# A change to a kernel

A Trainium2 kernel in raw Bass for eight cores. Each change is traced through the code before it is run; then its result is given, and at the end why.

## The inputs

From the reference program:

~~~python
kernel_name = 'mk_conv_preact_d1_conv_nchw192_9b1ea6'
_drawn_inputs = setup_inputs
def setup_inputs(seed: int = 0):
    np.random.seed(seed)
    _w = jnp.asarray
    def _rec_inputs():
        import jax
        import jax.numpy as jnp
        _gk = jax.random.key(seed)
        x = -0.0002221 + 1 * jax.random.normal(jax.random.fold_in(_gk, 1), (2, 192, 256, 256), jnp.float32)
        return x
    x = _rec_inputs()
    def _L0_conv_setup():
        import jax, jax.numpy as jnp
        import numpy as np
        DIM = 192
        HEADS = 8
        EPS = 1e-12
        def _l2norm(t):
            n = jnp.sqrt(jnp.sum(t * t, axis=-1, keepdims=True))
            return t / jnp.maximum(n, EPS)
        key = jax.random.key(seed)
        k1, k2, k3, k4 = jax.random.split(key, 4)
        b, c, h, w = (2, DIM, 256, 256)
        x = jax.random.normal(k1, (b, c, h, w), dtype=jnp.float32)
        qkv_w = jax.random.normal(k2, (3 * c, c), dtype=jnp.float32) * (1.0 / np.sqrt(c))
        dw_w = jax.random.normal(k3, (3 * c, 1, 3, 3), dtype=jnp.float32) * (1.0 / 3.0)
        proj_w = jax.random.normal(k4, (c, c), dtype=jnp.float32) * (1.0 / np.sqrt(c))
        temperature = jnp.ones((HEADS, 1, 1), dtype=jnp.float32)
        return {'x': x, 'qkv_w': qkv_w, 'dw_w': dw_w, 'proj_w': proj_w, 'temperature': temperature}
    _L0_conv_all = _L0_conv_setup()
    _L0_conv_in = {k: v for k, v in _L0_conv_all.items() if k in ('qkv_w', 'dw_w', 'proj_w', 'temperature', )}
    del _L0_conv_all
    return {
        "x": x,
        "L0_conv_qkv_w": _L0_conv_in["qkv_w"],
        "L0_conv_dw_w": _L0_conv_in["dw_w"],
        "L0_conv_proj_w": _L0_conv_in["proj_w"],
        "L0_conv_temperature": _L0_conv_in["temperature"],
    }
def setup_inputs(seed=0):
    import zlib
    import numpy as np
    out = dict(_drawn_inputs(seed))
    spreads = {'L0_conv_temperature': (1.0, 0.2)}
    factors = {}
    for name, (base, spread) in spreads.items():
        noise = np.random.default_rng([zlib.crc32(name.encode()), seed]).standard_normal(out[name].shape)
        drawn = base * np.exp(spread * noise) if base else spread * noise
        out[name] = jnp.asarray(drawn.astype(out[name].dtype))
    for name, factor in factors.items():
        out[name] = (out[name] * factor).astype(out[name].dtype)
    return out
~~~

## The kernel

This version passes the check below. Parts that the changes do not touch are left out, as marked.

~~~python
from contextlib import ExitStack
import numpy as np
from concourse import mybir
ALU = mybir.AluOpType
ACT = mybir.ActivationFunctionType
F32 = mybir.dt.float32
AX_X = mybir.AxisListType.X
CORES = 8
P = 128
BATCH, C, H, W = 2, 192, 256, 256
HEADS, HC = 8, 24
CHUNKS = 8
ROWS1 = H // CHUNKS
ROW_GROUPS, CHUNK_GROUPS = 2, 2
ROWS2 = ROWS1 // ROW_GROUPS
OWN = CHUNKS // CHUNK_GROUPS
REST = C - P
SETS1, SETS2 = ROWS1 + 2, ROWS2 + 2
# ... lines 19 to 22 left out
EXTRA = GROUP - HC
OUT_COLS = W + W // 2
LATE_HEADS = [6, 7, 4, 5]
HALF_HEADS = {"rest": [6, 7, 6, 7], "extra": [4, 5, 4, 5]}
GROUPS = 32
GN_EPS, NORM_EPS = 1e-5, 1e-12
BN = 512
GN_ROWS = 16
GN_CHUNK = GN_ROWS * W
# ... lines 32 to 37 stand in the diff
DMA = 16
TAPS = [(dy, dx) for dy in range(3) for dx in range(3)]
LAST = len(TAPS) - 1
CHUNK_HALVES, ROW_PAIRS = "own chunks, others", "even rows, odd rows"
TILES = {"k0": (8, C, None), "q0": (4, 0, None), "k_rest": (4, C + P, CHUNK_HALVES), "q_rest": (4, P, ROW_PAIRS),
         "v0": (8, 2 * C, None), "v_rest": (4, 2 * C + P, CHUNK_HALVES)}
NAMES = list(TILES)
SLOTS = {name: n for name, (n, _, _) in TILES.items()}
STAGE1, STAGE2 = NAMES[:4], NAMES[4:]
FIRST_SLOT = {name: sum(SLOTS[m] for m in NAMES[:i]) for i, name in enumerate(NAMES)}
ALL_SLOTS = sum(SLOTS.values())
QK_SLOTS = sum(SLOTS[m] for m in STAGE1)
USED_BY = {"k0": "v0", "q0": "v_rest"}
# ... lines 51 to 58 stand in the diff
    return tap_count(m, ROWS2 - 1, k) + half * (len(TAPS) - products(m, ROWS2 - 1))
def made(m, r, n):
    return sum(products(m, i) for i in range(r)) + n + 1
def added(m, r, n):
    return sum(products(m, i) - 1 for i in range(r) if products(m, i)) + n
U_RING = {"k0": 4, "q0": 4, "k_rest": 4, "q_rest": 2}
def u_schedule():
    def fills(g):
        tiles = STAGE2 if g >= SETS1 else ["q_rest"] + DVE_TILES if g % 2 else DVE_TILES
# ... lines 68 to 79 stand in the diff
    for r in range(ROWS1 + 1):
        if r:
            order += [(m, r - 1, j) for m in DVE_TILES for j in range(SLOTS[m] // 2)]
            if r % 2:
                order += [("row_pair", r - 1, 1)] + [("q_rest", r - 1, j) for j in range(2)]
        if r < ROWS1:
            if r % 2 == 0:
                order += [("row_pair", r, 0)]
            if r == 2:
                order += [("bias", 0, 0)]
    return order
def late_schedule():
    order = [("attn", 0, j) for j in range(4)]
# ... lines 93 to 98 stand in the diff
def attended_in(r):
    if r < 2:
        return []
    return [r - 2] if r < CAUGHT_UP else [r - 2, r - 1] if r == CAUGHT_UP else [r - 1]
def parted(r, fills):
    return [fills] if r == 2 else [fills[n:n + 2] for n in range(0, len(fills), 2)]
def conv_preact_core(nc, x_img, x_k, x_v, x_own, w_qkv_t, taps_in, proj_in, temperature, ident_in, group_avg_in, group_sel_in,
                     edge_mask_in, out):
# ... lines 107 to 112 stand in the diff
        return u_index[g, tile, SLOTS[tile] // 2 - 1] + 1
    def set_count(g):
        return max(n for f, n in u_index.items() if f[0] == g or f[:2] == (g + 1, "q_rest")) + 1
    def first_set(tile):
        return 0 if tile in STAGE1 else SETS1
    k_norms = nc.dram_tensor("k_norms", [C, CHUNKS], F32).ap()
    q_norms = nc.dram_tensor("q_norms", [C, OWN], F32).ap()
    with ExitStack() as ctx:
        nc.disable_value_cache = True
        ctx.enter_context(nc.allow_non_contiguous_dma("norms of a few KB are permuted"))
        def sb(name, shape, dt=F32):
            return ctx.enter_context(nc.sbuf_tensor(name, shape, dt))
        def sem(name):
            return ctx.enter_context(nc.semaphore(name))
# ... lines 127 to 131 left out
        gn = sb("gn", [P, 16])
# ... lines 133 to 144 left out
        conv_mem = sb("conv_mem", [P, 36, W])
        group_avg = conv_mem[:, 34, 0:P]
# ... lines 147 to 152 left out
        product_mem = sb("product_mem", [P, 16, W])
# ... lines 154 to 158 left out
        result_slots = result[:, :, :, :].rearrange("p q s w -> p (q s w)").rearrange("p (s w) -> p s w", w=W)
        conv = {"k0": two(0, 8) + [result_slots[:, 0:8]], "q0": two(16, 4) + [result_slots[:, 8:12]],
                "k_rest": two(24, 4) + [logits_mem[:, 0:4 * W].rearrange("p (s w) -> p s w", w=W)],
                "q_rest": [conv_mem[:, 32:36]] * 3,
                "v0": two(0, 8) + [conv_mem[:, 24:32], qk_mem[:, 2 * HEADS * W:].rearrange("p (s w) -> p s w", s=8)],
# ... lines 164 to 169 stand in the diff
            return conv[m][(r - 1) % 4] if r else conv[RING_OF[m]][(ROWS1 + r) % 3]
        k_t = qk_mem[:, 0:2 * C * CHUNKS].rearrange("p (x c s) -> p x c s", x=2, s=CHUNKS)
# ... lines 172 to 177 stand in the diff
        at_half = {"rest": at[:, CHUNKS:CHUNKS + OWN], "extra": at[:, CHUNKS + OWN:]}
        attended = [qk_mem[:, n * HEADS * W:(n + 1) * HEADS * W].rearrange("p (b w) -> p b w", b=4) for n in range(2)]
        proj = u_mem[:, u_start["k_rest"]:u_start["k_rest"] + HEADS * C].rearrange("p (h o) -> p h o", h=HEADS)
        v_extra = [u_mem[:, a:a + OWN * W].rearrange("p (s w) -> p s w", w=W)
                   for a in (u_start["k_rest"] + HEADS * C, u_start["k_rest"] + HEADS * C + OWN * W)]
        psum = ctx.enter_context(nc.psum_tensor("psum", [P, 8, BANK], F32))
        def small_bank(f):
            return psum[:, 2 + small_index[f] % 2, :]
        def late_bank(f):
            if f[:2] == ("projected", LAST_ROW) and f[2] >= 2:
                return psum[:, f[2] - 2, :]
            return psum[:, 2 + late_index[f] % LATE_BANKS, :]
# ... lines 190 to 196 stand in the diff
        product_made = {m: sem(f"product_made_{m}") for m in PRODUCTS}
        product_added = {m: sem(f"product_added_{m}") for m in PRODUCTS}
        taps_done = {m: sem(f"taps_done_{m}") for m in NAMES}
        small_ready, small_evac = sem("small_ready"), sem("small_evac")
        squared = sem("squared")
        scores_done = sem("scores_done")
        sums_ready, roots_ready, norms_ready, norm_step = sem("sums_ready"), sem("roots_ready"), sem("norms_ready"), sem("norm_step")
        norms_stored, scales_loaded = sem("norms_stored"), sem("scales_loaded")
        logits_ready, max_ready, exps_ready, soft_step, attn_ready = (sem("logits_ready"), sem("max_ready"), sem("exps_ready"),
                                                                     sem("soft_step"), sem("attn_ready"))
        proj_loaded, at_zeroed, attn_transposed = sem("proj_loaded"), sem("at_zeroed"), sem("attn_transposed")
        extra_copied, last_copied = [sem("extra_copied0"), sem("extra_copied1")], sem("last_copied")
        half_attended, attended_made, projected, late_evac = (sem("half_attended"), sem("attended_made"), sem("projected"),
                                                              sem("late_evac"))
        input_copied = sem("input_copied")
        out_stored = [sem("out_stored0"), sem("out_stored1")]
# ... lines 213 to 215 left out
        def used(engine, m, r):
            engine.wait_ge(small_ready, small_index[m, r, SLOTS[m] // 2 - 1 if m != "q_rest" else 1] + 1)
            engine.wait_ge(squared, squared_at[m, r, SLOTS[m] // 4 - 1])
        block = ctx.enter_context(nc.Block())
        @block.sync
        def _(sp):
            x_gn = x_img.rearrange("c h w -> (c h) w").rearrange("(p r) w -> p r w", p=P)
            def gn_load(k):
                r, n = GN_PARTS[k]
                sp.dma_start(gn_in[k % GN_RING][:, 0:n * W], x_gn[:, r:r + n, :]).then_inc(gn_loaded[k % GN_RING], DMA)
            def load_set(g):
                if g >= 2:
                    sp.wait_ge(u_ready, set_count(g - 2))
                source, t = (x_k, g) if g < SETS1 else (x_v, g - SETS1)
                sp.dma_start(x_ring[:, g % 2, :, :], source[:, t, :, :]).then_inc(x_loaded[g % 2], DMA)
            for k in range(GN_RING):
                gn_load(k)
            for k in range(GN_RING, len(GN_PARTS)):
                sp.wait_ge(gn_read, k - GN_RING + 1)
                gn_load(k)
            for tile, source in ((group_avg[:, :], group_avg_in), (group_sel[:, :, :], group_sel_in),
                                 (w_main[:, :], w_qkv_t[0:P, :]), (w_rest[0:REST, :], w_qkv_t[P:C, :]),
# ... lines 238 to 247 stand in the diff
                load_set(g)
                if g % 2 and 5 <= g < 5 + 2 * ROWS2:
                    copy_input((g - 5) // 2)
            def load_proj():
                sp.wait_ge(taps_done["k_rest"], tap_count("k_rest", ROWS1 - 1, LAST))
                sp.dma_start(proj, proj_in).then_inc(proj_loaded, DMA)
            v0_extra = [((GROUP * j + HC, OWN * half), REST * half + (EXTRA * j if j < 3 else GROUP)) for half in range(2) for j in range(4)]
            v_rest_extra = [((REST * half + GROUP * j + HC, 0), REST * half + GROUP + EXTRA * (j + 1)) for half in range(2) for j in range(2)]
            def copy_extra(r, tile, sources, copied, px=slice(0, W)):
                for rows, to in sources:
                    sp.dma_start(v_extra[r % 2][to:to + EXTRA, :, px],
                                 conv_of(tile, r)[rows[0]:rows[0] + EXTRA, rows[1]:rows[1] + OWN, px]).then_inc(copied, DMA)
            def gather_extra(r):
                if r >= 2:
                    sp.wait_ge(attended_made, 4 * (r - 1))
                sp.wait_ge(taps_done["v0"], tap_count("v0", r, LAST))
                copy_extra(r, "v0", v0_extra, extra_copied[r % 2])
                sp.wait_ge(taps_done["v_rest"], tap_count("v_rest", r, LAST))
# ... lines 266 to 269 left out
                    sp.wait_ge(taps_done["v0"], half_taps("v0", e, LAST))
                    copy_extra(LAST_ROW, "v0", v0_extra, copied, slice(P * e, P * (e + 1)))
                    sp.wait_ge(taps_done["v_rest"], half_taps("v_rest", e, LAST))
                    copy_extra(LAST_ROW, "v_rest", v_rest_extra, copied, slice(P * e, P * (e + 1)))
            def store_norms():
                sp.wait_ge(norms_ready, 1)
                inv = nrm[:, 3]
                at = FIRST_SLOT
# ... lines 278 to 282 left out
                sp.dma_start(q_norms[P:C, :], inv[0:REST, at["q_rest"]:at["q_rest"] + OWN]).then_inc(norms_stored, DMA)
                sp.wait_ge(norms_stored, 5 * DMA)
                sp.dma_start(row_scale[:, :], q_norms.rearrange("(h c) s -> (c s) h", h=HEADS)).then_inc(scales_loaded, DMA)
                sp.wait_ge(small_ready, small_index["row_pair", ROWS1 - 2, 1] + 1)
                sp.dma_start(u_mem[0:LQ, u_start["q_rest"]:u_start["q_rest"] + HEADS * LK],
                             k_norms.rearrange("(o c) s -> o (c s)", o=1).partition_broadcast(LQ)).then_inc(scales_loaded, DMA)
# ... lines 289 to 298 left out
            for q in range(2):
                sp.wait_ge(out_stored[q], DMA * ROWS2 // 2)
        @block.gpsimd
# ... lines 302 to 312 stand in the diff
                if r == 0:
                    pool.wait_ge(input_copied, DMA * ROWS2)
# ... lines 315 to 322 stand in the diff
                if r == 1:
                    pool.wait_ge(logits_ready, 1)
                    pool.memset(at, 0.0).then_inc(at_zeroed, 1)
# ... lines 326 to 329 left out
        def _(pe):
            pe.wait_ge(consts_loaded, CONSTS * DMA)
            pe.wait_ge(gn_dve, 1)
            pe.matmul(psum[:, 0, 0:2], group_avg[:, :], gn[:, 0:2], start=True, stop=True).then_inc(gn_pe, 1)
# ... lines 334 to 339 stand in the diff
                for i, m in enumerate(tiles, at):
                    n, col, halves = TILES[m]
                    rows, parts = (REST, 2) if halves else (P, 1)
                    for half in range(parts):
                        bias = bank[rows * half:rows * (half + 1), i:i + 1]
                        pe.matmul(bias, w_main[:, col:col + rows], gn_shift[:, 0:1], start=True, stop=False)
                        mm = pe.matmul(bias, w_rest[0:REST, col:col + rows], gn_shift[0:REST, 1:2], start=False, stop=True)
                return mm
            biases(STAGE1[:1], psum[:, 2, :]).then_inc(gn_pe, 1)
            seen = set()
            def first_conv(fills):
                for pair in (fills[n:n + 2] for n in range(0, len(fills), 2)):
                    last = []
                    for g, m, j in pair:
                        f = u_index[g, m, j]
# ... lines 355 to 364 stand in the diff
                            parts = [(bank[REST * half:REST * (half + 1)], REST, OWN * half + s, g) for half in range(2)]
                        elif halves == ROW_PAIRS:
                            parts = [(bank[REST * half:REST * (half + 1)], REST, s, g - 1 + half) for half in range(2)]
                        for to, width, s, x_set in parts:
                            pe.matmul(to, w_main[:, col:col + width], x_ring[:, x_set % 2, s:s + 3:2, :], start=True, stop=False)
                        last.append((parts, col))
                    for parts, col in last:
                        for to, width, s, x_set in parts:
                            rows, slot = slice(REST * (s % 2), REST * (s % 2 + 1)), CHUNKS + s // 2
                            mm = pe.matmul(to, w_rest[rows, col:col + width], x_ring[rows, x_set % 2, slot:slot + 2, :],
                                           start=False, stop=True)
                        mm.then_inc(u_ready, 1)
# ... lines 377 to 379 left out
            def convolve_row_pair(r, j):
# ... lines 381 to 385 left out
                for n in range(6):
                    ahead, dx = n // 3, n % 3
# ... lines 388 to 419 left out
            def by_pixels(r, fills):
# ... lines 421 to 429 left out
                first_conv(groups[4])
                if r % 2 == 0:
                    convolve_row_pair(r, 1)
                    to_pixels("q_rest", r, (0, 1))
# ... lines 434 to 442 stand in the diff
                    by_pixels(r - 1, step_fills1[r])
                else:
                    first_conv(step_fills1[0])
                if r == 0:
                    convolve_row_pair(r, 0)
                if r == 2:
                    free_small(("bias", 0, 0))
                    biases(STAGE2, small_bank(("bias", 0, 0))).then_inc(small_ready, 1)
# ... lines 451 to 453 left out
            def transpose_attn():
# ... lines 455 to 457 left out
                for j in range(4):
                    bank = late_bank(("attn", 0, j))
# ... lines 460 to 469 left out
            def attend_main(n):
                v0 = conv_of("v0", n)
# ... lines 472 to 480 left out
            def attend_half(n, phase):
# ... lines 482 to 487 left out
                for s in range(OWN):
                    for j in range(4):
                        part = "rest" if (j < 2) == (phase == 0) else "extra"
                        to = j if phase == 0 else (j + 2) % 4
# ... lines 492 to 496 left out
            def project(n):
                if n == 0:
                    pe.wait_ge(proj_loaded, DMA)
                order = [(h, j, half) for j in range(4) for half, h in enumerate((j, LATE_HEADS[j]))]
# ... lines 501 to 520 left out
            def attend_last(e):
                r, px, late = LAST_ROW, slice(P * e, P * (e + 1)), slice(W + P * e, W + P * (e + 1))
                v0, v_rest, extra = conv_of("v0", r), conv_of("v_rest", r), v_extra[r % 2]
                pe.wait_ge(taps_done["v0"], half_taps("v0", e, LAST))
# ... lines 525 to 530 left out
                pe.wait_ge(taps_done["v_rest"], half_taps("v_rest", e, LAST))
# ... lines 532 to 535 left out
                for phase in range(2):
                    if phase:
                        pe.wait_ge(half_attended, 4 * (r + 1 + e))
                    for s in range(OWN):
                        for j in range(4):
                            rest = (j < 2) == (phase == 0)
                            to = j if phase == 0 else (j + 2) % 4
# ... lines 543 to 547 left out
            def project_last(e):
                r = LAST_ROW
                order = [(h, j, half) for j in range(4) for half, h in enumerate((j, LATE_HEADS[j]))]
# ... lines 551 to 573 left out
            for r in range(1, ROWS2):
                parts = parted(r, step_fills2[r])
# ... lines 576 to 593 left out
        def _(act):
            def take_u(fills):
                for g, m, j in fills:
                    if g == SETS1 and j == 0:
                        act.wait_ge(bias_ready, 5)
                    if g == 0 and m == STAGE1[1] and j == 0:
                        act.wait_ge(bias_ready, 4)
                    f, t = u_index[g, m, j], g - first_set(m)
                    place = g % 4 if m != "q_rest" else g // 2 % 2
                    if j == 0 and g >= 4:
                        before = g - 4
                        if m == "q_rest":
                            act.wait_ge(small_ready, small_index["row_pair", before - 1, 1] + 1)
                        else:
                            tile, row, rows = (RING_OF[m], before, ROWS1) if before < SETS1 else (m, before - SETS1, ROWS2)
                            if row >= rows:
                                act.wait_ge(taps_done[tile], tap_count(tile, rows - 1, 5 if row == rows else LAST))
                            else:
                                if products(tile, row):
                                    act.wait_ge(product_made[tile], made(tile, row, products(tile, row) - 1))
                                row, k = (row - 1, 5) if products(tile, row) == 3 else (row, 2)
                                act.wait_ge(taps_done[tile], tap_count(tile, row, k))
# ... lines 616 to 622 stand in the diff
                        for s in range(2):
                            slot = FIRST_SLOT[m] + s0 + 2 * s
                            ins = act.activation(rows[:, s], bank[:, s], ACT.Identity, bias=edge_bias[:, edge, slot:slot + 1])
                    else:
                        i = NAMES.index(m)
                        ins = act.activation(rows, bank, ACT.Identity, bias=u_bias[:, i:i + 1])
                    ins.then_inc(u_evac, 1)
            def take_pixels(m, r, fills):
                for j in fills:
# ... lines 632 to 634 left out
                    if m == "k0":
                        to = k_t[:, j // 2, 0:P, 4 * (j % 2):4 * (j % 2 + 1)]
                    elif m == "k_rest":
                        to = k_t[:, j, P:C, :].rearrange("p c (e s) -> p c e s", e=2)
                    elif m == "q0":
                        to = q_t[:, r % 2, j, 0:P, :]
                    else:
                        to = q_t[:, :, j, P:C, :]
                    if m == "k_rest":
                        bank = small_bank(f).rearrange("p (s e c) -> p c e s", s=OWN, e=2)
                    elif m == "q_rest":
                        bank = small_bank(f).rearrange("p (s q c) -> p q c s", s=OWN, q=2)
                    else:
                        bank = small_bank(f).rearrange("p (s c) -> p c s", s=to.shape[2])
# ... lines 649 to 657 left out
            def square(m, r):
                if m in DVE_TILES:
                    act.wait_ge(taps_done[m], tap_count(m, r, LAST))
                if m == "q_rest":
                    act.wait_ge(small_evac, small_index["row_pair", r, 1] + 1)
                at = r // 2 if m == "q_rest" else r
                for s in range(SLOTS[m]):
                    n = squared_at[m, r, s // 4] - 1
                    if s % 4 == 0 and n:
                        act.wait_ge(squared, n)
                    slot = FIRST_SLOT[m] + s
                    ins = act.activation(junk[:, s % 4, :], conv_of(m, r)[:, s, :], ACT.Square, accum_out=sq_part[:, slot, at:at + 1])
                    if s % 4 == 3:
                        ins.then_inc(squared, 1)
# ... lines 672 to 684 left out
            def product(m, r, n):
                g, i = first_set(m) + r, NAMES.index(m)
                act.wait_ge(u_evac, u_count(g, m))
# ... lines 688 to 693 stand in the diff
                        act.wait_ge(product_added[tile], DMA * (added(tile, row, last) - 1))
                    to = product_of[m]
                act.activation(to, u[m][:, g % 4, :, n:n + W], ACT.Identity, scale=taps[:, i, n:n + 1]).then_inc(product_made[m], 1)
            def begin_products(tiles, r):
                for m in tiles:
                    product(m, r, 0)
# ... lines 700 to 706 stand in the diff
            act.wait_ge(bias_ready, 2)
            act.wait_ge(pads_zeroed, 1)
# ... lines 709 to 751 stand in the diff
                if r % 2 == 0:
                    take_row_pair(r, 1)
                    take_pixels("q_rest", r, (0, 1))
                    square("q_rest", r)
                elif r + 1 < ROWS1:
# ... lines 757 to 762 stand in the diff
                else:
                    take_u(step_fills1[0])
                    begin_products(DVE_TILES, r + 2)
                    take_row_pair(r, 0)
                if r == 2:
                    act.wait_ge(small_ready, small_index["bias", 0, 0] + 1)
                    act.activation(u_bias[:, len(STAGE1):], small_bank(("bias", 0, 0))[:, 0:len(STAGE2)], ACT.Identity).then_inc(small_evac, 1)
# ... lines 770 to 787 left out
            def take_out(n):
                if n >= 2:
                    act.wait_ge(out_stored[n % 2], DMA * (n // 2))
# ... lines 791 to 796 left out
                    ins = act.activation(logits[:, h, :], logits[:, h, :], ACT.Exp, bias=soft[:, 1, h:h + 1],
                                         accum_out=soft[:, 2, h:h + 1])
                ins.then_inc(exps_ready, 1)
# ... lines 800 to 807 stand in the diff
                if r == 2:
                    take_attn()
                for i, n in enumerate(attended_in(r)):
# ... lines 811 to 831 left out
            act.wait_ge(out_stored[r % 2], DMA * (r // 2))
            act.wait_ge(projected, 12 * r + 16)
            for s in range(2):
# ... lines 835 to 840 stand in the diff
                for j in range(n * W // BN):
# ... lines 842 to 849 stand in the diff
            dve.wait_ge(gn_pe, 1)
            dve.wait_ge(gn_dve, 1)
            dve.tensor_copy(gn[:, 4:5], psum[:, 0, 0:1]).then_inc(gn_step, 1)
            dve.tensor_tensor(gn[:, 2:3], gn[:, 0:1], psum[:, 0, 0:1], ALU.subtract).then_inc(gn_step, 1)
            dve.wait_ge(gn_step, 2)
            dve.scalar_tensor_tensor(gn[:, 5:6], gn[:, 2:3], gn[:, 2:3], gn[:, 1:2], ALU.mult, ALU.add).then_inc(gn_dve, 1)
            dve.wait_ge(gn_pe, 2)
            group = psum[:, 1, 0:4].rearrange("p (k v) -> p v k", v=2)
            dve.tensor_scalar(gn[:, 6:8], group[:, 1], GN_EPS, None, ALU.add).then_inc(gn_dve, 1)
            dve.tensor_scalar(gn_shift[:, :], group[:, 0], -1.0, None, ALU.mult)
            dve.wait_ge(gn_act, 1)
            dve.reciprocal(gn[:, 10:12], gn[:, 8:10]).then_inc(gn_step, 1)
            dve.wait_ge(gn_step, 3)
            dve.tensor_tensor(gn[:, 10:12], gn[:, 10:12], gn[:, 6:8], ALU.mult).then_inc(gn_step, 1)
            dve.wait_ge(gn_step, 4)
            dve.tensor_tensor(gn[:, 10:12], gn[:, 10:12], gn[:, 8:10], ALU.add).then_inc(gn_step, 1)
            dve.wait_ge(gn_step, 5)
            dve.tensor_scalar(gn[:, 12:14], gn[:, 10:12], 0.5, None, ALU.mult).then_inc(gn_step, 1)
            dve.wait_ge(gn_step, 6)
            dve.reciprocal(gn_scale[:, :], gn[:, 12:14]).then_inc(gn_dve, 1)
            dve.wait_ge(consts_loaded, CONSTS * DMA)
# ... lines 871 to 877 stand in the diff
                for i, m in list(enumerate(STAGE1))[part]:
# ... lines 879 to 884 stand in the diff
                for dx in range(3):
                    k = TAPS.index((2 * ahead, dx))
                    ins = dve.tensor_scalar(pair_diag[:, ahead, dx, :], ident[:, :], taps[:, i, k:k + 1], None, ALU.mult)
# ... lines 888 to 895 left out
            def half_tap(m, half, k):
                g, (dy, dx), first = SETS1 + LAST_ROW, TAPS[k], products(m, LAST_ROW)
                px = slice(P * half, P * (half + 1))
                acc = conv_of(m, LAST_ROW)[:, :, px]
                if k > first:
                    dve.wait_ge(taps_done[m], half_taps(m, half, k - 1))
                elif half == 0:
                    dve.wait_ge(product_added[m], DMA * added(m, LAST_ROW, k - 1))
                if dx == 0 and dy == 2:
                    dve.wait_ge(u_evac, u_count(g + dy, m))
                i = NAMES.index(m)
                dve.scalar_tensor_tensor(acc, u[m][:, (g + dy) % 4, :, dx + P * half:dx + P * (half + 1)], taps[:, i, k:k + 1], acc, ALU.mult,
                                         ALU.add).then_inc(taps_done[m], 1)
            def tap(m, r, k):
                g, (dy, dx) = first_set(m) + r, TAPS[k]
                acc = conv_of(m, r)
                if k == products(m, r):
                    if k:
                        dve.wait_ge(product_added[m], DMA * added(m, r, k - 1))
                else:
                    dve.wait_ge(taps_done[m], tap_count(m, r, k - 1))
                if dx == 0 and (dy == 2 or r == 0) or (k == products(m, r) and r == 0):
# ... lines 918 to 932 stand in the diff
                        if k >= products(m, r):
                            tap(m, r, k)
            def small(ins, semaphore, n):
                ins.then_inc(semaphore, 1)
                dve.wait_ge(semaphore, n)
            def sum_squares():
# ... lines 939 to 943 left out
                dve.tensor_tensor(sumsq[0:REST, a:], sumsq[0:REST, a:], odd_sumsq[:, :], ALU.add).then_inc(sums_ready, 1)
            def norms():
# ... lines 946 to 952 left out
            def make_logits():
                dve.wait_ge(scores_done, ROWS1)
                dve.wait_ge(scales_loaded, 2 * DMA)
# ... lines 956 to 961 left out
                dve.tensor_scalar(soft[:, 1], soft[:, 0], -1.0, None, ALU.mult).then_inc(max_ready, 1)
            def divide():
                dve.wait_ge(exps_ready, 1)
# ... lines 965 to 972 stand in the diff
                    if m == STAGE2[-1] and (r, k) in later:
                        later[r, k]()
            for half in range(2):
                for k in range(products("v0", LAST_ROW), len(TAPS)):
                    for m in STAGE2:
                        half_tap(m, half, k)
            dve.wait_ge(out_stored[LAST_ROW % 2], DMA * (LAST_ROW // 2))
            dve.wait_ge(projected, 12 * LAST_ROW + 16)
            for s in range(2, OWN):
                dve.tensor_copy(result[:, LAST_ROW % 2, s, :], late_bank(("projected", LAST_ROW, s))[:, 0:OUT_COLS]).then_inc(late_evac, 1)
def chunk_order(group):
    own = list(range(OWN * group, OWN * (group + 1)))
    return own + [s for s in range(CHUNKS) if s not in own]
def v_channels():
    main = [list(range(HC * h, HC * (h + 1))) for h in range(HEADS)]
    extra = main[4] + main[5]
    parts = [main[h] + extra[EXTRA * n:EXTRA * (n + 1)] for n, h in enumerate((0, 1, 2, 3, 6, 7))]
# ... lines 990 to 994 left out
        for half in range(2):
# ... lines 996 to 1004 left out
def kernel(x, L0_conv_qkv_w, L0_conv_dw_w, L0_conv_proj_w, L0_conv_temperature):
# ... lines 1006 to 1008 left out
    group_avg = np.where(p[:, None] // 4 == p[None, :] // 4, 0.25, 0.0).astype(np.float32)
# ... lines 1010 to 1016 left out
    for m in NAMES:
        _, col, halves = TILES[m]
# ... lines 1019 to 1036 left out
    for b in range(BATCH):
        for chunk_group in range(CHUNK_GROUPS):
            order = chunk_order(chunk_group)
# ... lines 1040 to 1063 left out
~~~

## The check

Each version is built for the chip and then run in the instruction-level simulator with its race detector on. The run must end, and the outputs must be finite and agree with the reference within bounds. A version can fail by a data race, a semaphore race, a deadlock, NaN or inf, wrong values, a read of memory that it has not written, or a refusal by the build. The simulator fills memory that was never written with NaN and refuses most reads of bytes that still belong to an earlier tile. The race detector takes semaphore waits and drains, with what follows from them, as order. Queue order serves between TensorE's matmuls and transposes, except in the row-tile case below; on another engine it does not order a compute instruction's write after an earlier compute instruction's read, whatever the distance. It also counts as data races, when nothing orders them, two engines on one PSUM bank and 32-partition quadrant, reads included; two matmuls from different row tiles of one tiling mode into one bank and quadrant; and two Pool instructions in which different Q7 cores both read or both write the same 16 partitions, the cores being counted from each operand's start partition. A wait on an engine's compute instruction covers its earlier compute instructions. Most reads of SBUF or PSUM bytes last written under another tensor's name are refused, padding included.

## Change 1, to the kernel above

~~~diff
--- before.py
+++ after.py
@@ -32,6 +32,8 @@
 GN_PER_PARTITION = C * H // P
 GN_PARTS = [(r, GN_ROWS) for r in range(0, GN_PER_PARTITION, GN_ROWS)][:-1] + [
     (GN_PER_PARTITION - 16, 8), (GN_PER_PARTITION - 8, 4), (GN_PER_PARTITION - 4, 4)]
+FOLD_AFTER = 17
+FOLDED = 6 * sum(n for _, n in GN_PARTS[:FOLD_AFTER]) * W // BN - 3
 X_SLOTS = CHUNKS + CHUNKS // 2
 GN_RING = 4
 BANK = 512
@@ -51,8 +53,9 @@
 RING_OF = {v: k for k, v in USED_BY.items()} | {m: m for m in STAGE1}
 DVE_TILES = ["k0", "q0", "k_rest"]
 PRODUCTS = {m: 2 for m in DVE_TILES + STAGE2}
+PRODUCTS["v_rest"] = 3
 def products(m, r):
-    return 0 if m in DVE_TILES and r == 0 else PRODUCTS[m]
+    return 0 if r == 0 else min(2, PRODUCTS[m]) if r == 1 else PRODUCTS[m]
 def tap_count(m, r, k):
     return sum(len(TAPS) - products(m, n) for n in range(r)) + k - products(m, r) + 1
 def half_taps(m, half, k):
@@ -68,12 +71,11 @@
         return [(g, m, j) for m in tiles for j in range(SLOTS[m] // 2)]
     first1 = fills(0) + fills(1) + fills(2)
     steps1 = [fills(r + 3) for r in range(ROWS1)]
-    steps1[-1] += fills(SETS1 + 1) + fills(SETS1 + 2)
+    steps1[-1] += fills(SETS1 + 1)
     steps2 = [fills(SETS1 + r + 3) if r + 3 < SETS2 else [] for r in range(ROWS2 + 1)]
+    steps2[0] = fills(SETS1 + 2) + steps2[0]
     return first1, steps1, steps2
 def fill_groups(r, fills):
-    if r + 1 == ROWS1:
-        return [[], [], [], fills[:2], fills[2:]]
     return [fills[2 * n:2 * n + 2] for n in range(4)] + [fills[8:]]
 def small_fill_schedule():
     order = []
@@ -93,6 +95,8 @@
     for n in range(ROWS2):
         order += [(what, n, j) for what in ("attended", "projected") for j in range(4)]
     return order
+FIRST_BANKS = [0, 1, 6, 7]
+WARM_UP = 7
 CAUGHT_UP = ROWS2 - 1
 LAST_ROW = ROWS2 - 1
 LATE_BANKS = 6
@@ -107,6 +111,7 @@
     first_fills1, step_fills1, step_fills2 = u_schedule()
     u_order = first_fills1 + sum(step_fills1, []) + sum(step_fills2, [])
     u_index = {f: n for n, f in enumerate(u_order)}
+    u_banks = [FIRST_BANKS[n % len(FIRST_BANKS)] if n < len(first_fills1) else n % 2 for n in range(len(u_order))]
     small_index = {f: n for n, f in enumerate(small_fill_schedule())}
     late_index = {f: n for n, f in enumerate(late_schedule())}
     def u_count(g, tile):
@@ -164,6 +169,7 @@
                 "v_rest": two(16, 4) + [conv_mem[:, 32:36], junk[:, :, :]]}
         product_of = {"k0": product_mem[:, 0:8], "q0": product_mem[:, 8:12], "k_rest": product_mem[:, 12:16],
                       "v0": product_mem[:, 0:8], "v_rest": product_mem[:, 8:12]}
+        v_rest_products = [product_mem[:, 8:12], product_mem[:, 12:16]]
         def conv_of(m, r):
             if m in STAGE1:
                 return conv[m][r % 3]
@@ -172,6 +178,7 @@
         q_t = qk_mem[:, 2 * C * CHUNKS:].rearrange("p (q x c s) -> p q x c s", q=2, x=2, s=OWN)
         gn_in = [u_mem[:, GN_CHUNK * q:GN_CHUNK * (q + 1)] for q in range(GN_RING)]
         bn = qk_mem[:, 0:GN_PER_PARTITION * W // BN * 6].rearrange("p (k s) -> p k s", s=6)
+        bn_stats = bn.rearrange("p k s -> p (k s)")
         k_scale = u_mem[0:LQ, u_start["q_rest"]:u_start["q_rest"] + HEADS * LK].rearrange("p (h n) -> p h n", h=HEADS)
         at = u_mem[:, u_start["q_rest"]:u_start["q_rest"] + 2 * CHUNKS * P].rearrange("p (s n) -> p s n", n=P)
         at_main = at[:, 0:CHUNKS]
@@ -190,7 +197,7 @@
         consts_loaded, late_consts_loaded = sem("consts_loaded"), sem("late_consts_loaded")
         gn_loaded = [sem(f"gn_loaded{q}") for q in range(GN_RING)]
         gn_read, gn_step, gn_dve = sem("gn_read"), sem("gn_step"), sem("gn_dve")
-        gn_pe, gn_act = sem("gn_pe"), sem("gn_act")
+        gn_pe, gn_act, bn_folded = sem("gn_pe"), sem("gn_act"), sem("bn_folded")
         weights_scaled, bias_ready, pads_zeroed, diag_made = sem("weights_scaled"), sem("bias_ready"), sem("pads_zeroed"), sem("diag_made")
         x_loaded = [sem("x_loaded0"), sem("x_loaded1")]
         u_ready, u_evac = sem("u_ready"), sem("u_evac")
@@ -238,10 +245,10 @@
                                  (w_rest[REST:P, :], w_qkv_t[P:C, :]), (edge_mask[:, :, :], edge_mask_in)):
                 sp.dma_start(tile, source).then_inc(consts_loaded, DMA)
             load_set(0)
-            load_set(1)
             for tile, source in ((taps[:, :, :], taps_in), (ident[:, :], ident_in),
                                  (temp[:, :], temperature.partition_broadcast(LQ))):
                 sp.dma_start(tile, source).then_inc(late_consts_loaded, DMA)
+            load_set(1)
             def copy_input(r):
                 sp.dma_start(out[:, r], x_own[:, r]).then_inc(input_copied, DMA)
             for g in range(2, SETS1 + 4):
@@ -302,11 +309,12 @@
         def _(pool):
             def add_product(m, r, n):
                 pool.wait_ge(product_made[m], made(m, r, n))
-                pool.dma_start(conv_of(m, r), product_of[m], accum_op=ALU.add).then_inc(product_added[m], DMA)
+                source = v_rest_products[n - 1] if m == "v_rest" else product_of[m]
+                pool.dma_start(conv_of(m, r), source, accum_op=ALU.add).then_inc(product_added[m], DMA)
             def add_products(tiles, r):
                 for n in range(1, max(PRODUCTS[m] for m in tiles)):
                     for m in tiles:
-                        if n < PRODUCTS[m]:
+                        if n < products(m, r):
                             add_product(m, r, n)
             def add_out(r):
                 pool.wait_ge(late_evac, late_index["projected", r, 3] + (5 if r == LAST_ROW else 1))
@@ -315,8 +323,7 @@
                 pool.dma_start(out[:, r], result[:, r % 2], accum_op=ALU.add).then_inc(out_stored[r % 2], DMA)
             for r in range(1, ROWS1):
                 add_products(DVE_TILES, r)
-            for r in range(2):
-                add_products(STAGE2, r)
+            add_products(STAGE2, 1)
             for r in range(ROWS2 + 1):
                 if r + 2 < ROWS2:
                     add_products(STAGE2, r + 2)
@@ -334,6 +341,8 @@
             pe.wait_ge(gn_dve, 2)
             pe.matmul(psum[:, 1, 0:2], group_sel[:, 0, :], gn[:, 4:6], start=True, stop=True)
             pe.matmul(psum[:, 1, 2:4], group_sel[:, 1, :], gn[:, 4:6], start=True, stop=True).then_inc(gn_pe, 1)
+            for n in range(WARM_UP):
+                pe.matmul(psum[:, 7, 0:W], group_avg[:, :], conv_mem[:, 35, :], start=n == 0, stop=n + 1 == WARM_UP)
             pe.wait_ge(gn_dve, 4)
             pe.wait_ge(weights_scaled, 2)
             def biases(tiles, bank, at=0):
@@ -355,10 +364,11 @@
                         if g not in seen:
                             seen.add(g)
                             pe.wait_ge(x_loaded[g % 2], DMA * (g // 2 + 1))
-                        if f >= 2:
-                            pe.wait_ge(u_evac, f - 1)
+                        before = [n for n in range(f) if u_banks[n] == u_banks[f]]
+                        if before:
+                            pe.wait_ge(u_evac, before[-1] + 1)
                         n, col, halves = TILES[m]
-                        bank = psum[:, f % 2, :]
+                        bank = psum[:, u_banks[f], :]
                         s = 4 * (j // 2) + j % 2
                         parts = [(bank, P, s, g)]
                         if halves == CHUNK_HALVES:
@@ -434,9 +444,9 @@
                 elif r + 1 < ROWS1:
                     convolve_row_pair(r + 1, 0)
                 make_scores(r)
-            first_conv(first_fills1[:2])
+            first_conv(first_fills1[:4])
             biases(STAGE1[1:], psum[:, 3, :], 1).then_inc(gn_pe, 1)
-            first_conv(first_fills1[2:])
+            first_conv(first_fills1[4:])
             pe.wait_ge(bias_ready, 4)
             for r in range(ROWS1):
                 if r:
@@ -616,7 +626,7 @@
                     act.wait_ge(u_ready, f + 1)
                     s0 = 4 * (j // 2) + j % 2
                     rows = u[m][:, place, s0:s0 + 3:2, 1:W + 1]
-                    bank = psum[:, f % 2, :].rearrange("p (s w) -> p s w", s=2)
+                    bank = psum[:, u_banks[f], :].rearrange("p (s w) -> p s w", s=2)
                     first = 1 if m == "q_rest" else 0
                     if t in (first, (SETS1 if m in STAGE1 else SETS2) - 1):
                         edge = 0 if t == first else 1
@@ -688,6 +698,14 @@
                 if n == 0:
                     free_conv(m, r)
                     to = conv_of(m, r)
+                elif m == "v_rest":
+                    if added(m, r, 0):
+                        act.wait_ge(product_added[m], DMA * added(m, r, 0))
+                    else:
+                        act.wait_ge(product_added["q0"], DMA * added("q0", ROWS1 - 1, PRODUCTS["q0"] - 1))
+                    if n == 2 and r == 2:
+                        act.wait_ge(product_added["k_rest"], DMA * added("k_rest", ROWS1 - 1, PRODUCTS["k_rest"] - 1))
+                    to = v_rest_products[n - 1]
                 else:
                     tile, row, last = (m, r, n) if m in STAGE1 or added(m, r, n) > 1 else (RING_OF[m], ROWS1 - 1, PRODUCTS[RING_OF[m]])
                     if added(tile, row, last) > 1:
@@ -700,7 +718,7 @@
                     product(m, r, 1)
             def end_products(tiles, r):
                 for m in tiles:
-                    for n in range(2, PRODUCTS[m]):
+                    for n in range(2, products(m, r)):
                         product(m, r, n)
             act.wait_ge(gn_dve, 3)
             act.activation(gn[:, 8:10], gn[:, 6:8], ACT.Sqrt).then_inc(gn_act, 1)
@@ -709,43 +727,29 @@
             act.wait_ge(late_consts_loaded, LATE_CONSTS * DMA)
             n = u_count(1, DVE_TILES[-1])
             take_u(first_fills1[:n])
-            begin_products(DVE_TILES, 1)
-            taken, n = n, u_count(2, DVE_TILES[0])
-            take_u(first_fills1[taken:n])
-            end_products(DVE_TILES, 1)
-            take_u(first_fills1[n:])
+            product("k0", 1, 0)
+            take_u(first_fills1[n:n + 2])
+            product("k0", 1, 1)
+            take_u(first_fills1[n + 2:n + 4])
+            product("q0", 1, 0)
+            product("q0", 1, 1)
+            take_u(first_fills1[n + 4:n + 6])
+            product("k_rest", 1, 0)
+            product("k_rest", 1, 1)
+            take_u(first_fills1[n + 6:])
             def take_step(r, fills):
                 groups = fill_groups(r, fills)
-                if r + 1 == ROWS1:
-                    square("k0", r)
-                    square("q0", r)
                 take_u(groups[0])
                 take_pixels("k0", r, (0, 1))
-                if r + 2 < ROWS1:
-                    end_products(DVE_TILES[:1], r + 2)
                 take_u(groups[1])
                 take_pixels("k0", r, (2, 3))
-                if r + 2 == ROWS1:
-                    product("v0", 0, 0)
-                elif r + 2 < ROWS1:
-                    end_products(DVE_TILES[1:], r + 2)
                 take_u(groups[2])
-                if r + 2 == ROWS1:
-                    product("v0", 0, 1)
                 take_pixels("q0", r, (0, 1))
-                if r + 1 < ROWS1:
-                    square("k0", r)
-                if r + 2 == ROWS1:
-                    product("v_rest", 0, 0)
+                square("k0", r)
                 take_u(groups[3])
                 take_pixels("k_rest", r, (0, 1))
-                if r + 1 < ROWS1:
-                    square("q0", r)
-                if r + 2 == ROWS1:
-                    product("v_rest", 0, 1)
+                square("q0", r)
                 take_u(groups[4])
-                if r + 2 == ROWS1:
-                    begin_products(STAGE2, 1)
                 square("k_rest", r)
                 if r + 3 < ROWS1:
                     begin_products(DVE_TILES[:1], r + 3)
@@ -757,6 +761,9 @@
                     take_row_pair(r + 1, 0)
                 if r + 3 < ROWS1:
                     begin_products(DVE_TILES[1:], r + 3)
+                elif r + 2 >= ROWS1:
+                    begin_products(STAGE2, r + 3 - ROWS1)
+                    end_products(STAGE2, r + 3 - ROWS1)
             for r in range(ROWS1):
                 if r:
                     take_step(r - 1, step_fills1[r])
@@ -800,8 +807,6 @@
             take_step(ROWS1 - 1, step_fills2[0])
             act.wait_ge(sums_ready, 1)
             act.activation(nrm[:, 0], sumsq[:, :], ACT.Sqrt).then_inc(roots_ready, 1)
-            begin_products(STAGE2, 2)
-            end_products(STAGE2, 2)
             for r in range(1, ROWS2):
                 parts = parted(r, step_fills2[r])
                 take_u(sum(parts[0:1], []))
@@ -835,6 +840,13 @@
                 act.activation(result[:, r % 2, s, :], late_bank(("projected", r, s))[:, 0:OUT_COLS], ACT.Identity).then_inc(late_evac, 1)
         @block.vector
         def _(dve):
+            def fold(parts, chunks):
+                dve.wait_ge(gn_read, parts)
+                dve.bn_aggr(gn[:, 0:2], bn_stats[:, 0:6 * chunks]).then_inc(bn_folded, 1)
+                dve.wait_ge(bn_folded, 1)
+                dve.memset(bn_stats[:, FOLDED:FOLDED + 1], float(BN * chunks)).then_inc(bn_folded, 1)
+                dve.tensor_copy(bn_stats[:, FOLDED + 1:FOLDED + 2], gn[:, 0:1]).then_inc(bn_folded, 1)
+                dve.tensor_scalar(bn_stats[:, FOLDED + 2:FOLDED + 3], gn[:, 1:2], float(BN * chunks), None, ALU.mult).then_inc(bn_folded, 1)
             at = 0
             for k, (_, n) in enumerate(GN_PARTS):
                 dve.wait_ge(gn_loaded[k % GN_RING], DMA * (k // GN_RING + 1))
@@ -842,8 +854,11 @@
                     ins = dve.bn_stats(bn[:, at, :], gn_in[k % GN_RING][:, BN * j:BN * (j + 1)])
                     at += 1
                 ins.then_inc(gn_read, 1)
+                if k + 1 == FOLD_AFTER:
+                    fold(k + 1, at)
             dve.wait_ge(gn_read, len(GN_PARTS))
-            dve.bn_aggr(gn[:, 0:2], bn.rearrange("p k s -> p (k s)")).then_inc(gn_dve, 1)
+            dve.wait_ge(bn_folded, 4)
+            dve.bn_aggr(gn[:, 0:2], bn_stats[:, FOLDED:]).then_inc(gn_dve, 1)
             rows = u_mem[:, :].rearrange("p (r w) -> p r w", w=PAD)
             dve.memset(rows[:, :, 0:1], 0.0)
             dve.memset(rows[:, :, PAD - 1:PAD], 0.0).then_inc(pads_zeroed, 1)
@@ -871,7 +886,7 @@
             dve.wait_ge(gn_dve, 4)
             dve.tensor_scalar(w_main[:, :], w_main[:, :], gn_scale[:, 0:1], None, ALU.mult).then_inc(weights_scaled, 1)
             dve.tensor_scalar(w_rest[:, :], w_rest[:, :], gn_scale[:, 1:2], None, ALU.mult).then_inc(weights_scaled, 1)
-            for part, bank in ((slice(0, 1), 2), (slice(1, len(STAGE1)), 3)):
+            def biases(part, bank):
                 dve.wait_ge(gn_pe, 3 + part.start)
                 dve.tensor_copy(u_bias[:, part], psum[:, bank, part]).then_inc(bias_ready, 1)
                 dve.wait_ge(bias_ready, 1 + 2 * part.start)
@@ -879,6 +894,7 @@
                     slots = slice(FIRST_SLOT[m], FIRST_SLOT[m] + SLOTS[m])
                     ins = dve.tensor_scalar(edge_bias[:, :, slots], edge_mask[:, :, slots], u_bias[:, i:i + 1], None, ALU.mult)
                 ins.then_inc(bias_ready, 1)
+            biases(slice(0, 1), 2)
             dve.wait_ge(late_consts_loaded, LATE_CONSTS * DMA)
             i = NAMES.index("q_rest")
             for ahead in range(2):
@@ -918,15 +934,20 @@
                     dve.wait_ge(u_evac, u_count(g + dy, m))
                 i = NAMES.index(m)
                 if k == 0:
+                    if m in STAGE2:
+                        used(dve, RING_OF[m], ROWS1 - 3)
                     dve.tensor_scalar(acc, u[m][:, (g + dy) % 4, :, dx:dx + W], taps[:, i, k:k + 1], None, ALU.mult).then_inc(
                         taps_done[m], 1)
                     return
                 dve.scalar_tensor_tensor(acc, u[m][:, (g + dy) % 4, :, dx:dx + W], taps[:, i, k:k + 1], acc, ALU.mult,
                                          ALU.add).then_inc(taps_done[m], 1)
-            for dy in range(3):
-                for m in DVE_TILES:
-                    for dx in range(3):
-                        tap(m, 0, 3 * dy + dx)
+            def first_row(tiles, done=0):
+                order = [(m, 3 * dy + dx) for dy in range(3) for m in tiles for dx in range(3)]
+                for m, k in order[done:]:
+                    tap(m, 0, k)
+            tap("k0", 0, 0)
+            biases(slice(1, len(STAGE1)), 3)
+            first_row(DVE_TILES, 1)
             for r in range(1, ROWS1):
                 for k in range(len(TAPS)):
                     for m in DVE_TILES:
@@ -965,8 +986,9 @@
                 small(dve.reciprocal(soft[:, 3], soft[:, 2]), soft_step, 3)
                 dve.tensor_tensor(logits[:, :, :], logits[:, :, :],
                                   soft[:, 3].rearrange("p (h o) -> p h o", o=1).to_broadcast([LQ, HEADS, LK]), ALU.mult).then_inc(attn_ready, 1)
-            later = {(1, 2): sum_squares, (1, 3): norms, (1, LAST): make_logits, (2, 4): divide}
-            for r in range(LAST_ROW):
+            later = {(1, 3): sum_squares, (1, 4): norms, (2, 2): make_logits, (2, 6): divide}
+            first_row(STAGE2)
+            for r in range(1, LAST_ROW):
                 order = [(m, k) for k in range(len(TAPS)) for m in STAGE2 if k >= products(m, r)]
                 for m, k in order:
                     tap(m, r, k)
~~~

### Trace

1. Hunks in order.
 - FOLD_AFTER, FOLDED: a number of parts, and a column of `bn_stats`.
 - `PRODUCTS["v_rest"] = 3`; `products` gives 0 at row 0, at most 2 at row 1.
 - Fills of set SETS1+2 move from the last stage-1 step to `steps2[0]`; `fill_groups` loses its special case.
 - FIRST_BANKS, WARM_UP and `u_banks`: PSUM banks 0, 1, 6, 7.
 - `v_rest_products`: `product_mem` 8:12 and 12:16.
 - `bn_stats` view; semaphore `bn_folded`.
 - SP: `load_set(1)` moves after the late constants.
 - Pool: new source for v_rest and the `n < products(m, r)` limit.
 - PE: warm-up matmuls, bank waits, four fills before the second bias.
 - ACT: v_rest branch in `product`, new order of products.
 - DVE: `fold`, split `biases`, `first_row`, `used` for STAGE2, later moments for norms.

2. Fold. GN_PER_PARTITION is 192·256/128 = 384. Seventeen parts give 272 rows, so 136 chunks, and FOLDED = 816−3 = 813. `bn_aggr` over 0:816 waits for `gn_read` 17, and the three writes to 813..815 follow `bn_folded` ≥ 1. The last aggregate waits for 4 and reads 1152−813 = 339 = 3·113 columns, each written by `bn_stats` or the fold. As (count, mean, count·variance) triples this is consistent. Whether the builder accepts an odd number of triples is not printed.

3. Banks. `first_fills1` has 8+10+8 = 26 fills. f=4 returns to bank 0 and waits for `u_evac` 1. f=24 and f=25 use banks 0 and 1; f=22 and f=23 use 6 and 7. f=26 uses bank 0, whose predecessor is 24, so PE waits for `u_evac` 25. That also covers the evacuations of 22 and 23, so nothing later on PE in banks 6 and 7 meets ACT. The warm-up writes bank 7 from PE only. It reads `conv_mem[:, 35, :]`, which is 256 columns, the size of `group_sel`; the lines that would place `group_sel` there are left out.

4. Start-up order: can the early tap deadlock? `tap("k0", 0, 0)` waits for `u_evac` 4. ACT evacuates f=0..3 after `bias_ready` 2, which `biases(slice(0, 1), 2)` supplies beforehand. PE issues these four fills into four banks with no evacuation wait, then the second biases raise `gn_pe` to 4. DVE then brings `bias_ready` to 3 and 4, and ACT's wait for 4 at q0 passes. No cycle.

5. Row 0 of stage 2. `conv_of("v0", 0)` is `conv["k0"][32 % 3 = 2]`, last held by k0 row 29. The new `used(dve, RING_OF[m], ROWS1 - 3)` names row 29 and waits for both the PE transposes and the squares. Set 36 now arrives in `take_step(31)`. Its ACT wait is `tap_count("k0", 31, 5)`, which DVE passes before `first_row(STAGE2)` needs that set. This closes.

6. v_rest products from row 2 on. ACT's branch for n ≥ 1 is
 `if added(m, r, 0): act.wait_ge(product_added[m], DMA * added(m, r, 0))`.
 For r=2: `added(v_rest, 2, 0)` = products(1)−1 = 1, so both n=1 and n=2 wait only for 16, which is row 1's addition. The targets differ (8:12 for n=1, 12:16 for n=2), so the product buffers do not clash.

7. What then separates the two additions? Pool's `add_products(STAGE2, 2)` issues n=1 for v0 and v_rest, then n=2 for v_rest. Each `add_product` waits only for `product_made[m]`: made(v_rest, 2, 1) = 2+2 = 4, and made(v_rest, 2, 2) = 5. Then comes
 `pool.dma_start(conv_of(m, r), source, accum_op=ALU.add)`.
 Both DMAs read and write the same bytes of `conv_of("v_rest", 2)`. ACT may set `product_made` to 5 while the n=1 DMA is in flight, since n=2 waited only for row 1.

8. Could the old wait still serve? The other branch of `product` waits for `DMA * (added(tile, row, last) - 1)`, which for n=2 would mean the n=1 addition had landed. v_rest no longer enters that branch. The DVE wait `DMA * added(m, r, k - 1)` = 16·3 = 48 at k=3 comes after both and orders neither against the other. Could Pool's queue order do it? The Trainium skill's page on DMA says two DMAs through the same engine and queue are not ordered in their writes. It adds that an accumulating DMA beside another access of the same bytes can lose an addition unless the earlier DMA's semaphore is awaited. No such wait exists, so this is an unordered pair of read-modify-writes at row 2, and it repeats on each later row with three products.

9. The last row. The closing loop is unchanged:
 `for k in range(products("v0", LAST_ROW), len(TAPS)): for m in STAGE2: half_tap(m, half, k)`.
 products("v0", 15) = 2, so `half_tap("v_rest", half, 2)` is issued although products("v_rest", 15) = 3. In it `first` = 3, k=2 is not greater, and for half 0 the wait is `added(v_rest, 15, 1)`. That leaves out the n=2 addition, which Pool's limit `n < products(m, r)` still issues on the same accumulator. DVE therefore reads and writes those bytes beside the n=2 DMA.

10. Further effects there. Tap 2 is counted twice, once by DVE and once through the product, so values would also be wrong. Each half raises `taps_done["v_rest"]` by 7, while `half_taps` counts 9−3 = 6. The wait `half_taps("v_rest", 0, LAST)` is then met after k=7, before k=8 finishes, so SP's copies and PE's reads can overlap a DVE write. Whether ACT's row loop calls `end_products` for rows 3 and up is in left-out lines. Row 2 is printed: `take_step(31)` runs `begin_products(STAGE2, 2)` and `end_products(STAGE2, 2)`.

11. Evacuation waits for reused sets: with products = 3, `take_u` waits for `made(...)` and `tap_count(tile, row - 1, 5)`. For row 2 that is 9+(5−2+1) = 13, which covers the dy=1 reads of the set. This holds.

12. Weighing. The first fault met is at v_rest row 2: two accumulating DMAs on one conv tile with no wait between them. The missing order does not depend on the schedule. The last row adds another unordered access, a miscounted semaphore and a doubled tap, all later. The forecast is a data race.

Verdict before the run: it fails with a data race (chance of passing: 3 in 100).

### Result

The version failed with a data race.

~~~text
RaceCondition: Single-core race (core 0)
READ(conv_mem) without proper synchronization with prior op WRITE(conv_mem) that updates product_added_v_rest to 32, but this READ only waited on product_added_v_rest >= 16. Both are SDMA packets (numbered per (queue, engine) ring, over the whole run, in the order their producers registered them): prior is packets on SWDGE queue 0 (qPoolDynamic) engines 0,1,2,3,4,5,6,7,8,9,10,11,12,13,14,15 (#96 on engine 0); current is packets on SWDGE queue 0 (qPoolDynamic) engines 0,1,2,3,4,5,6,7,8,9,10,11,12,13,14,15 (#97 on engine 0): same ring (engine 0), but no packet from #96 up to (not including) #97  [cut]
Prior Instruction I-688 :  PL DMACopy wait:S[product_made_v_rest]>=4 out=[dt.float32@conv_mem_set+5120:[[9216, 128], [1, 1024]]] in=[dt.float32@product_mem_set+2048:[[4096, 128], [1, 1024]]] queue=qPoolDynamic mode=Copy oob_is_err=True cce_op=AluOpType.add single_packet=False ant_dge_precooked=False  update:S[product_added_v_rest]+=16
Current Instruction I-690 :  PL DMACopy wait:S[product_made_v_rest]>=5 out=[dt.float32@conv_mem_set+5120:[[9216, 128], [1, 1024]]] in=[dt.float32@product_mem_set+3072:[[4096, 128], [1, 1024]]] queue=qPoolDynamic mode=Copy oob_is_err=True cce_op=AluOpType.add single_packet=False ant_dge_precooked=False  update:S[product_added_v_rest]+=16
~~~

## Trying a fix

Steps 7 and 8 found it: I-690 waits only for `product_made_v_rest` 5, while I-688's addition brings `product_added_v_rest` to 32. Pool must wait. Step 9's loop needs a guard. Unnamed there: row 2's v_rest taps start at k=3, so key `(2, 2)` never runs `make_logits`.

~~~diff
--- before.py
+++ after.py
@@ -310,4 +310,6 @@
             def add_product(m, r, n):
                 pool.wait_ge(product_made[m], made(m, r, n))
+                if n > 1:
+                    pool.wait_ge(product_added[m], DMA * added(m, r, n - 1))
                 source = v_rest_products[n - 1] if m == "v_rest" else product_of[m]
                 pool.dma_start(conv_of(m, r), source, accum_op=ALU.add).then_inc(product_added[m], DMA)
@@ -987,5 +989,5 @@
                 dve.tensor_tensor(logits[:, :, :], logits[:, :, :],
                                   soft[:, 3].rearrange("p (h o) -> p h o", o=1).to_broadcast([LQ, HEADS, LK]), ALU.mult).then_inc(attn_ready, 1)
-            later = {(1, 3): sum_squares, (1, 4): norms, (2, 2): make_logits, (2, 6): divide}
+            later = {(1, 3): sum_squares, (1, 4): norms, (2, 3): make_logits, (2, 6): divide}
             first_row(STAGE2)
             for r in range(1, LAST_ROW):
@@ -998,5 +1000,6 @@
                 for k in range(products("v0", LAST_ROW), len(TAPS)):
                     for m in STAGE2:
-                        half_tap(m, half, k)
+                        if k >= products(m, LAST_ROW):
+                            half_tap(m, half, k)
             dve.wait_ge(out_stored[LAST_ROW % 2], DMA * (LAST_ROW // 2))
             dve.wait_ge(projected, 12 * LAST_ROW + 16)
~~~

At row 2 Pool now waits for 16·2 = 32 before the n=2 addition, and likewise on later rows. The last row starts v_rest at k=3, so each half counts six taps, as `half_taps` does. `make_logits` runs before `divide`. The main risk is left-out code: ACT's row loop must call `end_products` for rows 3 and up, or Pool deadlocks; an unseen use of `product_mem` 12:16 could also race. A pass is somewhat more likely than not. Chance of passing: 72 in 100.

The patched version passed the check.

The run confirms the patch in the simulator; it was not run on a chip. It cures the fault: each n=2 addition into v_rest now follows the n=1 addition. That gives up only the overlap of the two and holds later Pool work behind the wait. The same wait before ACT's n=2 product would also do. The forecast's doubt about left-out `end_products` calls is settled, but the two DVE hunks were not tested alone.

## Why change 1 failed

The rule comes from the Trainium skill's page on DMA: an accumulating DMA reads its destination and writes it later, nothing holds the bytes in between, and a wait on the earlier DMA's semaphore orders the two. Before the change v_rest had one addition per row, so no such pair existed within a row. A chip could be harmed: shared rings do not order the writes, and additions can be lost (not run on a chip).

The trace in hindsight. The forecast was right, by the reported cause. Steps 6 to 8 decided it. Step 6's "wait only for 16" and step 7's "n=2 waited only for row 1" are false for n=2; step 7's other "only", on `add_product`, is true. At row 2 ACT's n=2 product also waits for the last k_rest addition, by `if n == 2 and r == 2`. That wait orders nothing between the two v_rest additions, so the conclusion stands.

The second fault, in steps 9 and 10, is absent from the patched version, whose last loop tests `k >= products(m, LAST_ROW)`.

The trace missed one: the key `(2, 2)` never fires, so `divide` would likely wait for ever on `exps_ready` (not run). The patched version uses `(2, 3)`.

The pass settles step 2's doubt about 113 triples for the simulator. It also answers step 10's question: without a third product on rows 3 and up, Pool's wait could not have ended. Step 3's `group_sel` rested on left-out lines.

To carry over. When a change raises the number of accumulating DMAs into the same bytes, check that each is ordered after the previous one's completion, for example by its own wait or by a wait ahead of what it waits for; a source that is ready proves nothing by itself about the earlier addition. Then recheck every loop start and table key that assumed the old count.
